# A change to a kernel

A Trainium2 kernel in Tile. Each change is traced through the code before it is run; then its result is given, and at the end why.

## The reference

~~~python
import numpy as np
import jax
import jax.numpy as jnp
def _softmax(x, axis=-1):
    return jax.nn.softmax(x, axis=axis)
def _gelu(x):
    return jax.nn.gelu(x, approximate=True)
def _silu(x):
    return jax.nn.silu(x)
def _sigmoid(x):
    return jax.nn.sigmoid(x)
def _layernorm(x, axis=-1, eps=1e-5):
    m = jnp.mean(x, axis=axis, keepdims=True)
    v = jnp.var(x, axis=axis, keepdims=True)
    return (x - m) / jnp.sqrt(v + eps)
def _scatter_add(tgt, idx, src, axis=0):
    return tgt.at[idx].add(src)
def _segment_sum(src, seg, n):
    return jax.ops.segment_sum(src, seg, n)
kernel_name = 'mk_adj_resnorm_d2_adj_512_ea45e1'
def setup_inputs(seed: int = 0):
    np.random.seed(seed)
    _w = jnp.asarray
    def _rec_inputs():
        import jax
        import jax.numpy as jnp
        _gk = jax.random.key(seed)
        x = -0.0005207 + 1.001 * jax.random.normal(jax.random.fold_in(_gk, 1), (3327, 512), jnp.float32)
        _a = jax.random.bernoulli(jax.random.fold_in(_gk, 2), 0.00120228, (3327, 3327))
        _a = jnp.logical_or(_a, jnp.swapaxes(_a, -1, -2))
        _a = jnp.logical_or(_a, jnp.eye(3327, dtype=bool))
        _af = _a.astype(jnp.float32)
        adj = _af
        return x, adj
    x, adj = _rec_inputs()
    def _L0_gnn_setup():
        import jax, jax.numpy as jnp
        import numpy as np
        N, F, H, FO = (4096, 512, 4, 128)
        NEG_INF = -10000000000.0
        LRELU_ALPHA = 0.2
        key = jax.random.key(seed)
        k_x, k_a, k_w, k_as, k_an = jax.random.split(key, 5)
        X = jax.random.normal(k_x, (N, F), dtype=jnp.float32)
        A = (jax.random.uniform(k_a, (N, N)) < 0.01).astype(jnp.float32)
        A = jnp.minimum(A + jnp.eye(N, dtype=jnp.float32), 1.0)
        W = jax.random.normal(k_w, (H, F, FO), dtype=jnp.float32) * 0.05
        b = jnp.zeros((H, FO), dtype=jnp.float32)
        a_self = jax.random.normal(k_as, (H, FO), dtype=jnp.float32) * 0.05
        a_neigh = jax.random.normal(k_an, (H, FO), dtype=jnp.float32) * 0.05
        return {'X': X, 'A': A, 'W': W, 'b': b, 'a_self': a_self, 'a_neigh': a_neigh}
    _L0_gnn_all = _L0_gnn_setup()
    _L0_gnn_in = {k: v for k, v in _L0_gnn_all.items() if k in ('W', 'b', 'a_self', 'a_neigh', )}
    del _L0_gnn_all
    def _L1_gnn_setup():
        import jax, jax.numpy as jnp
        import numpy as np
        N = 6144
        D_IN = 512
        D_OUT = 512
        DENSITY = 0.005
        key = jax.random.key(seed)
        ks = jax.random.split(key, 12)
        x = jax.random.normal(ks[0], (N, D_IN), dtype=jnp.float32)
        adj_a = (jax.random.uniform(ks[1], (N, N)) < DENSITY).astype(jnp.float32)
        adj_b = (jax.random.uniform(ks[2], (N, N)) < DENSITY).astype(jnp.float32)
        W_sa = jax.random.normal(ks[3], (D_IN, D_OUT), dtype=jnp.float32) * (1.414 / np.sqrt(D_IN + D_OUT))
        a_sa = jax.random.normal(ks[4], (1, 2 * D_OUT), dtype=jnp.float32) * (1.414 / np.sqrt(1 + 2 * D_OUT))
        stdv = 1.0 / np.sqrt(D_OUT)
        W_gcnb = jax.random.uniform(ks[5], (D_IN, D_OUT), minval=-stdv, maxval=stdv, dtype=jnp.float32)
        b_gcnb = jax.random.uniform(ks[6], (D_OUT,), minval=-stdv, maxval=stdv, dtype=jnp.float32)
        s = 1.0 / np.sqrt(2 * D_IN)
        Wa = jax.random.uniform(ks[7], (1, 2 * D_IN), minval=-s, maxval=s, dtype=jnp.float32)
        ba = jax.random.uniform(ks[8], (1,), minval=-s, maxval=s, dtype=jnp.float32)
        Wb = jax.random.uniform(ks[9], (1, 2 * D_IN), minval=-s, maxval=s, dtype=jnp.float32)
        bb = jax.random.uniform(ks[10], (1,), minval=-s, maxval=s, dtype=jnp.float32)
        return {'x': x, 'adj_a': adj_a, 'adj_b': adj_b, 'W_sa': W_sa, 'a_sa': a_sa, 'W_gcnb': W_gcnb, 'b_gcnb': b_gcnb, 'Wa': Wa, 'ba': ba, 'Wb': Wb, 'bb': bb}
    _L1_gnn_all = _L1_gnn_setup()
    _L1_gnn_in = {k: v for k, v in _L1_gnn_all.items() if k in ('W_sa', 'a_sa', 'W_gcnb', 'b_gcnb', 'Wa', 'ba', 'Wb', 'bb', )}
    del _L1_gnn_all
    return {
        "x": x,
        "adj": adj,
        "L0_gnn_W": _L0_gnn_in["W"],
        "L0_gnn_b": _L0_gnn_in["b"],
        "L0_gnn_a_self": _L0_gnn_in["a_self"],
        "L0_gnn_a_neigh": _L0_gnn_in["a_neigh"],
        "L1_gnn_W_sa": _L1_gnn_in["W_sa"],
        "L1_gnn_a_sa": _L1_gnn_in["a_sa"],
        "L1_gnn_W_gcnb": _L1_gnn_in["W_gcnb"],
        "L1_gnn_b_gcnb": _L1_gnn_in["b_gcnb"],
        "L1_gnn_Wa": _L1_gnn_in["Wa"],
        "L1_gnn_ba": _L1_gnn_in["ba"],
        "L1_gnn_Wb": _L1_gnn_in["Wb"],
        "L1_gnn_bb": _L1_gnn_in["bb"],
    }
def reference(x, adj, L0_gnn_W, L0_gnn_b, L0_gnn_a_self, L0_gnn_a_neigh, L1_gnn_W_sa, L1_gnn_a_sa, L1_gnn_W_gcnb, L1_gnn_b_gcnb, L1_gnn_Wa, L1_gnn_ba, L1_gnn_Wb, L1_gnn_bb):
    import jax
    import jax.numpy as jnp
    def _L0_gnn_ref(X, A, W, b, a_self, a_neigh):
        import jax, jax.numpy as jnp
        import numpy as np
        N, F, H, FO = (4096, 512, 4, 128)
        NEG_INF = -10000000000.0
        LRELU_ALPHA = 0.2
        feats = jnp.einsum('nf,hfo->hno', X, W)
        e_s = jnp.einsum('hno,ho->hn', feats, a_self)
        e_n = jnp.einsum('hno,ho->hn', feats, a_neigh)
        logits = e_s[:, :, None] + e_n[:, None, :]
        logits = jnp.where(logits > 0, logits, LRELU_ALPHA * logits)
        logits = logits + NEG_INF * (1.0 - A)[None, :, :]
        attn = jax.nn.softmax(logits, axis=-1)
        out = jnp.einsum('hnm,hmo->hno', attn, feats)
        out = out + b[:, None, :]
        out = jnp.transpose(out, (1, 0, 2)).reshape(X.shape[0], -1)
        return jax.nn.relu(out)
    def _L1_gnn_ref(x, adj_a, adj_b, W_sa, a_sa, W_gcnb, b_gcnb, Wa, ba, Wb, bb):
        import jax, jax.numpy as jnp
        import numpy as np
        N = 6144
        D_IN = 512
        D_OUT = 512
        DENSITY = 0.005
        type_sum_a = adj_a @ x
        type_sum_b = adj_b @ x
        attn_a = jax.nn.sigmoid(jnp.concatenate([type_sum_a, x], axis=1) @ Wa.T + ba)
        attn_b = jax.nn.sigmoid(jnp.concatenate([type_sum_b, x], axis=1) @ Wb.T + bb)
        h = x @ W_sa
        Hd = h.shape[1]
        s_left = h @ a_sa[0, :Hd]
        s_right = h @ a_sa[0, Hd:]
        scores = s_left[:, None] + s_right[None, :]
        e = jnp.where(adj_a != 0, jnp.exp(-jax.nn.leaky_relu(scores, 0.01)), 0.0)
        attn = e / (jnp.sum(e, axis=1, keepdims=True) + 1e-05)
        x_a = attn @ h
        x_b = adj_b @ (x @ W_gcnb) + b_gcnb
        return jax.nn.sigmoid(attn_a * x_a + attn_b * x_b)
    x = _layernorm(x + _L0_gnn_ref(x, adj, L0_gnn_W, L0_gnn_b, L0_gnn_a_self, L0_gnn_a_neigh), axis=-1)
    x = _layernorm(x + _L1_gnn_ref(x, adj, adj, L1_gnn_W_sa, L1_gnn_a_sa, L1_gnn_W_gcnb, L1_gnn_b_gcnb, L1_gnn_Wa, L1_gnn_ba, L1_gnn_Wb, L1_gnn_bb), axis=-1)
    return x
~~~

## The kernel

This version passes the check below. Parts that the changes do not touch are left out, as marked.

~~~python
from contextlib import ExitStack
import concourse.bass as bass
import concourse.tile as tile
from concourse import mybir
from concourse.masks import make_identity
from concourse._compat import with_exitstack
F32 = mybir.dt.float32
AF = mybir.ActivationFunctionType
ALU = mybir.AluOpType
AX = mybir.AxisListType
PSUM = bass.MemoryType.PSUM
P = 128
LN_EPS = 1e-5
I32 = mybir.dt.int32
BF16 = mybir.dt.bfloat16
BIG = 1e30
# ... lines 17 to 23 stand in the diff
U = 6
GB = 7
AT = 12
NCOL = 8
GRP = 4
CH = 512
def halves_of(nt):
    return [
        [m0 + 4 * c + s for s in range(4) for c in range(4) if m0 + 4 * c + s < m1] for m0, m1 in ((0, 16), (16, nt))
    ]
def pairs_of(nt):
    ms = sum(halves_of(nt), [])
    return list(zip(ms[::2], ms[1::2]))
def row_bcast(src, n, offset=0):
    return bass.AP(tensor=src.tensor, offset=src.offset + offset, ap=[[0, P], [1, n]])
# ... lines 39 to 44 left out
def top8(nc, pool, dst, src, width, tag, i):
    for r in range(S // 8):
        nc.vector.max(dst[:, 8 * r : 8 * r + 8], src)
        if 8 * (r + 1) < S:
            rest = pool.tile([P, width], F32, tag=f"top{tag}", name=f"top{tag}{i}_{r}", bufs=2)
            nc.vector.match_replace(rest, dst[:, 8 * r : 8 * r + 8], src, 0.0)
            src = rest
@with_exitstack
def sparse_pass(
    ctx: ExitStack,
    tc: tile.TileContext,
    flag: bass.AP,
    x: bass.AP,
    xB: bass.AP,
# ... lines 59 to 64 stand in the diff
    a_neigh: bass.AP,
    W_sa: bass.AP,
    a_sa: bass.AP,
    W_g: bass.AP,
    b_g: bass.AP,
    Wa: bass.AP,
    ba: bass.AP,
    Wb: bass.AP,
    bb: bass.AP,
    out: bass.AP,
):
    nc = tc.nc
    N, F = out.shape
    NP = x.shape[0]
    H, FO = a_self.shape
    KT = F // P
    NT = NP // P
    assert len(CAPS) == NT == sum(NG) and NP == N + 1
    HC = F // 2 + H
    ROW = F + 2 * H
    chunks = list(range(0, NP, CH))
    T0 = (0, NG[0])
    ctx.enter_context(tc.manual_schedule())
    const = ctx.enter_context(tc.tile_pool(name="const", bufs=1))
# ... lines 89 to 94 stand in the diff
            out=dst, out_offset=bass.IndirectOffsetOnAxis(ap=rows, axis=0), in_=src, in_offset=None,
            bounds_check=last, oob_is_err=last is None,
        ).ins
        tc.declare_no_dep(put, group=group, reason="their rows are disjoint")
        tc.add_to_no_dep_group(group, put)
        nc.gpsimd.nop(nofuse=True)
    x1a = ctx.enter_context(tc.tile_pool(name="x1a", bufs=1))
    x1 = [x1a.tile([P, NG[0], ROW], F32, name="x1a"), None]
    srt = [const.tile([P, n, LW], I32, name=f"srt{i}") for i, n in enumerate(NG)]
    ident = const.tile([P, P], F32, name="ident")
    ones = const.tile([P, P], F32, name="ones")
# ... lines 106 to 121 stand in the diff
    p0 = tc.alloc_tile_pool(name="p0", bufs=1, side="right")
    psl = tc.alloc_tile_pool(name="psl", bufs=1, space=PSUM, side="right")
    pj = tc.alloc_tile_pool(name="pj", bufs=1, side="left")
    psf = tc.alloc_tile_pool(name="psf", bufs=2, space=PSUM, side="left")
    w0 = pj.tile([P, KT, 2, HC], F32, name="w0")
    nc.sync.dma_start(w0, W0)
    a_rows = []
    for s, a in enumerate((a_neigh, a_self)):
        a_row = pj.tile([P, F], F32, name=f"a_row{s}")
        nc.scalar.dma_start(a_row, row_bcast(a, F))
        a_rows.append(a_row)
    xcs = {}
    def load_x(i):
        if i < len(chunks):
            cw = min(CH, NP - chunks[i])
            xc = xcs[i] = pj.tile([P, KT, CH], F32, tag="xc", name=f"xc{i}", bufs=3)
            nc.sync.dma_start(xc[:, :, :cw], xB[i] if cw == CH else xL)
    halves = halves_of(NT)
    loaded = {}
    def load_adj(i):
        cw = min(CH, NP - chunks[i])
        for q, (a, b) in enumerate(pairs_of(NT)):
            at = p0.tile([P, 2, CH], F32, tag="at", name=f"at{i}_{a}", bufs=AT)
            nc.sync.dma_start(at[:, :, :cw], adjB[i, q] if cw == CH else adjL[q])
# ... lines 146 to 151 left out
    for s in range(2):
        a_row = pj.tile([P, F], F32, name=f"asa_row{s}")
        nc.scalar.dma_start(a_row, row_bcast(a_sa, F, s * F))
        asa_rows.append(a_row)
    load_x(1)
    for i in range(len(chunks)):
        load_adj(i)
        load_x(i + 2)
    nc.vector.memset(ones, 1.0)
    make_identity(nc, ident)
    pow2 = p0.tile([P, 4, 32], BF16, name="pow2")
    nc.gpsimd.memset(pow2, 0.0)
    pq = p0.tile([P, 8], I32, name="pq")
    nc.gpsimd.iota(pq, pattern=[[-16, 8]], base=0, channel_multiplier=1)
    inside = p0.tile([P, 8], F32, name="inside")
    nc.vector.tensor_scalar(inside, pq, 0, None, ALU.is_ge)
    upto = p0.tile([P, 8], F32, name="upto")
    nc.vector.tensor_scalar(upto, pq, 15, None, ALU.is_le)
    nc.vector.tensor_mul(inside, inside, upto)
    nc.vector.tensor_scalar(inside, inside, 256.0, None, ALU.mult)
    nc.vector.tensor_scalar(pq, pq, 127, None, ALU.add)
# ... lines 173 to 178 stand in the diff
    )
    NM = max(NG)
    degs = p0.tile([P, ND, NM], F32, name="degs")
    nc.gpsimd.iota(
        degs, pattern=[[-1, ND], [0, NM]], base=ND - 1, channel_multiplier=0,
        allow_small_or_imprecise_dtypes=True,
    )
    before = p0.tile([P, P], F32, name="before")
    nc.gpsimd.memset(before, 1.0)
    nc.gpsimd.affine_select(
        before, before, pattern=[[1, P]], compare_op=ALU.is_gt, fill=0.0, base=0, channel_multiplier=-1
    )
    all1 = p0.tile([P, ND * NM], F32, name="all1")
# ... lines 192 to 198 stand in the diff
            (nc.vector, nc.gpsimd)[s].tensor_mul(
                prod,
                w0[:, :, hh, 0 : 2 * FO].rearrange("p k (h o) -> p k h o", h=2),
                a_rows[s][:, hh * 2 * FO : (hh + 1) * 2 * FO]
                .rearrange("p (k h o) -> p k h o", k=1, h=2)
                .to_broadcast([P, KT, 2, FO]),
            )
            nc.vector.tensor_reduce(w0[:, :, s, 2 * FO + 2 * hh : 2 * FO + 2 * hh + 2], prod, AX.X, ALU.add)
    zrow = p0.tile([1, ROW], F32, name="zrow")
    nc.gpsimd.memset(zrow, 0.0)
    nc.gpsimd.memset(zrow[:, F : F + 1], BIG)
    nc.gpsimd.dma_start(table1[N:NP, :], zrow)
# ... lines 211 to 219 stand in the diff
            for s in range(2):
                src = w[0:1, s * F : (s + 1) * F].rearrange("o (k p) -> p (o k)", p=P)
# ... lines 222 to 227 stand in the diff
    for s in range(2):
        for k in range(KT):
# ... lines 230 to 235 stand in the diff
        xc = xcs[i]
        o = t * P - chunks[i]
        pf = psf.tile([P, 2, 512], F32, tag="pf", name=f"pf{t}")
        for k, hh in ((k, hh) for hh in range(2) for k in range(KT)):
            nc.tensor.matmul(
                pf[:, hh, :HC], xc[:, k, o : o + P], w0[:, k, hh, :], start=(k == 0), stop=(k == KT - 1)
            )
# ... lines 243 to 249 stand in the diff
    widths = [32 * ((len(ms) + 3) // 4) for ms in halves]
    vs, pvs, ents, cands, codes_left = {}, {}, {}, {}, {}
    def span(i):
# ... lines 253 to 259 stand in the diff
            for m in ms:
                c, s = (m - 16 * half) // 4, (m - 16 * half) % 4
                nc.tensor.matmul(
# ... lines 263 to 268 stand in the diff
            )
    def turn_codes(i):
        for j in range(span(i)[1]):
            if j % 2 == 0:
                two = psl.tile([P, 2, 2 * P], F32, tag="pv", name=f"pv{i}_{j}", bufs=2)
            pv = pvs[i, j] = two[:, j % 2, :]
            for half, w in enumerate(widths):
                nc.tensor.transpose(
                    pv[:, half * P : half * P + w], vs[i][:w, half, j * P : (j + 1) * P], ident[:w, :w]
                )
    def top_codes(i):
        ent = ents[i] = p0.tile([P, 4, S], F32, tag="ent", name=f"ent{i}", bufs=2)
        for j in range(span(i)[1]):
            top8(nc, p0, ent[:, j, :], pvs[i, j][:, : P + widths[1]], P + widths[1], "v", f"{i}_{j}")
    def decode(i):
        _, nt, _, _ = span(i)
        ent = ents[i]
        bn = p0.tile([P, 4, S], I32, tag="bn", name=f"bn{i}")
        nc.vector.tensor_copy(bn[:, :nt], ent[:, :nt])
        nc.vector.tensor_scalar(bn[:, :nt], bn[:, :nt], 255, None, ALU.bitwise_and)
        code = codes_left[i] = p0.tile([P, 4, S], F32, tag="code", name=f"code{i}")
        nc.vector.tensor_sub(code[:, :nt], ent[:, :nt], bn[:, :nt])
        cand = cands[i] = p0.tile([P, 4, LEVELS, S], F32, tag="cand", name=f"cand{i}")
        bit = p0.tile([P, 4, S], F32, tag="bit", name=f"bit{i}")
        for lv in range(LEVELS):
            nc.vector.tensor_scalar(
                bit[:, :nt].bitcast(I32), code[:, :nt].bitcast(I32), 0x7F800000, None, ALU.bitwise_and
            )
            nc.vector.tensor_add(cand[:, :nt, lv, :], bit[:, :nt], bn[:, :nt])
            nc.vector.tensor_sub(code[:, :nt], code[:, :nt], bit[:, :nt])
    def pick(i):
        t0, nt, g, l0 = span(i)
        nc.vector.tensor_reduce(ovf[:, t0 : t0 + nt, 0], codes_left[i][:, :nt], AX.X, ALU.max)
        nc.vector.tensor_scalar(ovf[:, t0 : t0 + nt, 1], ents[i][:, :nt, S - 1], -255.0, None, ALU.add)
        key = p0.tile([P, 4, S], F32, tag="key", name=f"key{i}")
        for j in range(nt):
            top8(nc, p0, key[:, j, :], cands[i][:, j].rearrange("p l s -> p (l s)"), LEVELS * S, "c", t0 + j)
        nc.vector.tensor_scalar(ovf[:, t0 : t0 + nt, 2], key[:, :nt, S - 1], -255.0, None, ALU.add)
        some = p0.tile([P, 4, S], F32, tag="some", name=f"some{i}")
        nc.vector.tensor_scalar(some[:, :nt], key[:, :nt], 255.5, None, ALU.is_gt)
        nc.vector.tensor_reduce(deg[g][:, l0 : l0 + nt], some[:, :nt], AX.X, ALU.add)
        low = p0.tile([P, 4, S], I32, tag="low", name=f"low{i}")
        nc.vector.tensor_copy(low[:, :nt], key[:, :nt])
        nc.vector.tensor_scalar(low[:, :nt], low[:, :nt], 255, 4, ALU.bitwise_and, ALU.logical_shift_left)
        nc.vector.tensor_scalar(
            key[:, :nt].bitcast(I32), key[:, :nt].bitcast(I32), 23, None, ALU.logical_shift_right
        )
        nc.vector.tensor_add(low[:, :nt], low[:, :nt], key[:, :nt].bitcast(I32))
# ... lines 317 to 323 stand in the diff
        oh = p0.tile([P, ND * NM], F32, tag="oh", name=f"oh{g}")[:, : ND * n]
        nc.vector.tensor_tensor(
            oh.rearrange("p (v t) -> p v t", v=ND), degs[:, :, :n],
            deg[g].rearrange("p (o t) -> p o t", o=1).to_broadcast([P, ND, n]), ALU.is_equal,
        )
        hot[g] = oh
    def rank_b(g):
        n = NG[g]
# ... lines 332 to 337 left out
        tots = p0.tile([P, ND * NM], F32, tag="tots", name=f"tots{g}")[:, :w]
        nc.vector.tensor_copy(tots, tot[:, :w])
        cum = p0.tile([P, ND * NM], F32, tag="cum", name=f"cum{g}")[:, :w]
        nc.vector.tensor_tensor_scan(cum, all1[:, :w], tots, 0.0, ALU.mult, ALU.add)
# ... lines 342 to 344 left out
        rk = p0.tile([P, NM], F32, tag="rk", name=f"rk{g}")
        nc.vector.tensor_reduce(rk[:, :n], cum.rearrange("p (v t) -> p t v", v=ND), AX.X, ALU.add)
        ranki = p0.tile([P, NM], I32, tag="ranki", name=f"ranki{g}", bufs=2)
# ... lines 348 to 354 left out
    def sort(g, ranki, queue):
        put = lambda t: scatter(f"lists{g}", lists[g][:, :], ranki[:, t : t + 1], st[:, T0[g] + t, :])
        tasks.extend(lambda t=t: put(t) for t in range(NG[g]))
        tasks.append(lambda: queue.dma_start(srt[g], lists[g].rearrange("(t p) w -> p t w", p=P)))
        if g == 0:
            tasks.extend(lambda j=j: own_x(j) for j in range(NG[0]))
    def own_x(j):
        nc.gpsimd.indirect_dma_start(
            out=row1(j)[:, 0:F], out_offset=None, in_=x, in_offset=bass.IndirectOffsetOnAxis(ap=own(j), axis=0)
# ... lines 364 to 381 stand in the diff
            t = next(ts, None)
            if t is not None:
                features(t)
                later(3)
    NC0 = NG[0] * P // CH
    assert NG[0] * P % CH == 0
    more(3)
    rankis = [None, None]
    for i in range(len(chunks)):
# ... lines 391 to 397 left out
        decode(i)
        pick(i)
        if i == NC0 - 1:
# ... lines 401 to 406 stand in the diff
    pj.release()
    gp = ctx.enter_context(tc.tile_pool(name="gp", bufs=1))
# ... lines 409 to 427 stand in the diff
        nc.vector.bn_stats(st6, y)
        nc.vector.bn_aggr(mv, st6)
    def rsqrt(pool, mv, n, tag):
# ... lines 431 to 436 left out
        nc.vector.tensor_scalar(r.bitcast(I32), t.bitcast(I32), -1.0, float(0x5F3759DF), ALU.mult, ALU.add)
        for _ in range(3):
            nc.vector.tensor_mul(t, r, r)
            nc.vector.scalar_tensor_tensor(t, t, -0.5, v, ALU.mult, ALU.mult)
            nc.vector.scalar_tensor_tensor(r, t, 1.5, r, ALU.add, ALU.mult)
        nc.vector.scalar_tensor_tensor(d, mv[:, :n, 0], -1.0, r, ALU.mult, ALU.mult)
        return r, d
    class Norm:
# ... lines 445 to 447 left out
        def add(self, k, y):
            if self.mv is None:
# ... lines 450 to 455 left out
            self.first, self.mv = k + 1, None
            return done
    first = list(range(NG[0]))
# ... lines 459 to 477 stand in the diff
        nc.vector.tensor_mul(w[:, :c], w[:, :c], den.to_broadcast([P, c, H]))
    def attend(j):
# ... lines 480 to 488 stand in the diff
                else:
# ... lines 490 to 496 stand in the diff
        for k in range(KT):
            nc.tensor.transpose(pt[:, k, :], row1(j)[:, k * P : (k + 1) * P], ident)
    def columns2(j):
        xt1 = m0.tile([P, KT, P], F32, tag="xt1", name=f"xt1_{j}")
        nc.scalar.copy(xt1, turned[j])
        pcol = psx.tile([P, NCOL], F32, tag="pcol", name=f"pcol{j}", bufs=2)
        for k in range(KT):
            nc.tensor.matmul(pcol, xt1[:, k, :], v1[:, k, :], start=(k == 0), stop=(k == KT - 1))
        turned[j] = pcol
    def columns3(j):
        nc.vector.tensor_copy(row1(j)[:, F : F + NCOL], turned[j])
    def publish(j, scale, shift):
        row = row1(j)[:, 0:F]
        nc.scalar.activation(row, row, AF.Identity, scale=scale, bias=shift)
        col = row1(j)[:, F : F + NCOL]
        t = m0.tile([P, NCOL], F32, tag="shifted", name=f"shifted{j}")
        nc.vector.scalar_tensor_tensor(t, v1sum, shift, bias8, ALU.mult, ALU.add)
        nc.vector.scalar_tensor_tensor(col, col, scale, t, ALU.mult, ALU.add)
        scatter("table1", table1[:, :], own(j), row1(j), N - 1)
    AHEAD = 3
    for i in range(AHEAD):
        got[order0[i]] = gather(table0, order0[i])
    sort(1, rankis[1], nc.sync)
    later(len(tasks))
    psl.release()
# ... lines 522 to 527 stand in the diff
        nc.tensor.matmul(psum, ones, v1[:, k, :], start=(k == 0), stop=(k == KT - 1))
    nc.vector.tensor_copy(v1sum, psum)
    norm = Norm(m0, "n0", {3, 7, 11, 15, 19, 22, 23, 24, 25})
    weigh_a(order0[0])
    weigh_b(order0[0])
    ready = [[], []]
# ... lines 534 to 541 stand in the diff
        ready = [ready[1], []]
        if 2 <= i < NT + 2:
            columns2(order0[i - 2])
        if i < NT:
            attend(order0[i])
# ... lines 547 to 553 stand in the diff
                k0, scale, shift = done
                ready[1] = [
                    (order0[k], scale[:, k - k0 : k - k0 + 1], shift[:, k - k0 : k - k0 + 1]) for k in range(k0, i)
# ... lines 557 to 565 left out
    m1 = ctx.enter_context(tc.tile_pool(name="m1", bufs=2))
# ... lines 567 to 571 left out
    by_len = sorted(range(NT), key=lambda j: CAPS[j])
# ... lines 573 to 576 left out
    while short or long:
        order += long[:1] + short[:1]
        short, long = short[1:], long[1:]
# ... lines 580 to 593 stand in the diff
        nc.vector.tensor_add(gate[:, 0:2], gate[:, 4:6], row1(j)[:, F + 4 : F + 6])
        for i in range(1, len(got[j])):
# ... lines 596 to 610 stand in the diff
                    left -= 1
# ... lines 612 to 634 stand in the diff
                elif s0 + i not in two:
                    single.append(g[:, i, 0:F])
        if not sums_of_two:
            plain[j] = ps.tile([P, F], F32, tag="acc", name=f"acc1_{j}", bufs=2)
# ... lines 639 to 645 stand in the diff
        src = sums[j] if half == 0 else zs[j, "sp"]
        pt = (ps, ps1)[half].tile([P, KT, P], F32, tag="pt", name=f"pt{half}_{j}")
        for k in range(KT):
            nc.tensor.transpose(pt[:, k, :], src[:, k * P : (k + 1) * P], ident)
        sT = zs[j, half] = m1.tile([P, KT, P], F32, tag=f"sT{half}", name=f"sT{half}_{j}")
        nc.scalar.copy(sT, pt)
# ... lines 652 to 658 left out
    norm = Norm(m1, "n1", ends)
    at_ = lambda i: order[i] if 0 <= i < NT else None
    for i in range(3):
        got[at_(i)] = gather(table1, at_(i))
# ... lines 663 to 666 left out
    for i in range(NT + 3):
        j, j1, jp, jpp = at_(i), at_(i + 1), at_(i - 1), at_(i - 2)
        if at_(i + 3) is not None:
            got[at_(i + 3)] = gather(table1, at_(i + 3))
        if jp is not None:
            sp = zs[jp, "sp"] = m1.tile([P, F], F32, tag="sp", name=f"sp{jp}")
            nc.scalar.activation(sp, plain[jp], AF.Copy, scale=gates[jp][:, 1:2])
            turn(jp, 0)
            turn(jp, 1)
        if j is not None:
            plain_sum(j, False)
            weighted(j, 0)
        if jpp is not None:
            za = zs[jpp] = m1.tile([P, F], F32, tag="za", name=f"za{jpp}", bufs=GRP + 3)
            nc.vector.scalar_tensor_tensor(za, bias_g, gates[jpp][:, 1:2], proj[jpp], ALU.mult, ALU.add)
            nc.scalar.activation(za, za, AF.Tanh, scale=0.5)
        if jp is not None:
            project(jp, 0)
        if j is not None:
            plain_sum(j, True)
            weighted(j, 1)
        if jp is not None:
# ... lines 689 to 691 left out
        if ready:
            k0, scale, shift = ready
# ... lines 694 to 729 left out
):
    nc = tc.nc
    N, F = x.shape
    H, _, FO = W0.shape
    KT = F // P
    NT = (N + P - 1) // P
# ... lines 736 to 750 left out
    const = ctx.enter_context(tc.tile_pool(name="const", bufs=1))
    ident = const.tile([P, P], F32, name="ident")
# ... lines 753 to 774 left out
    def normalise(pool, t0, tiles, stats):
        nt = len(tiles)
# ... lines 777 to 791 left out
    with tc.tile_pool(name="feats", bufs=1) as feats_pool:
        feats = feats_pool.tile([P, NT, F], F32, name="feats")
        with tc.tile_pool(name="p0", bufs=1) as p0, tc.tile_pool(name="p0s", bufs=2) as p0s, tc.tile_pool(
            name="p0ps", bufs=2, space=PSUM
        ) as ps0:
# ... lines 797 to 809 left out
            for c0 in range(0, N, CH):
# ... lines 811 to 813 left out
                for t in range(c0 // P, (c0 + cw + P - 1) // P):
                    r, o = rows(t), t * P - c0
                    pe = ps0.tile([P, 2 * H], F32, tag="pe", name=f"pe{t}")
                    pf = ps0.tile([P, F], F32, tag="pf", name=f"pf{t}")
# ... lines 818 to 832 left out
            MC = (N + NC3 - 1) // NC3
            for t in range(NT):
                r = rows(t)
                for c in range(NC3):
                    m0, mw = c * MC, min(MC, N - c * MC)
# ... lines 838 to 846 left out
            es = ecol[:, :, 0:H]
# ... lines 848 to 855 left out
        NB, G = 512, 4
        with tc.tile_pool(name="m0", bufs=2) as m0p, tc.tile_pool(name="m0o", bufs=1, space=PSUM) as pso, tc.tile_pool(
# ... lines 858 to 930 left out
    hg = ctx.enter_context(tc.tile_pool(name="hg", bufs=1))
    hf = hg.tile([P, NT, F], F32, name="hf")
    gf = hg.tile([P, NT, F], F32, name="gf")
    NCOL = 6
    pc = hg.tile([P, NT, NCOL], F32, name="pc")
# ... lines 936 to 938 left out
    with tc.tile_pool(name="p1", bufs=1) as p1, tc.tile_pool(name="p1s", bufs=2) as p1s, tc.tile_pool(
        name="p1ps", bufs=2, space=PSUM
    ) as ps1:
# ... lines 942 to 945 left out
        v1 = p1.tile([P, KT, NCOL], F32, name="v1")
# ... lines 947 to 981 left out
    NB = NJ * P
    with tc.tile_pool(name="m1", bufs=2) as m1p, tc.tile_pool(name="m1o", bufs=1, space=PSUM) as pso, tc.tile_pool(
        name="m1t", bufs=2, space=PSUM
    ) as pst:
        for n0 in range(0, N, NB):
# ... lines 987 to 995 left out
            acc = m1p.tile([P, 3, NB], F32, tag="acc", name=f"acc{n0}", bufs=1)
            nc.gpsimd.memset(acc, 0.0)
            pa = [pso.tile([P, F], F32, tag=f"pa{j}", name=f"pa{j}_{n0}") for j in range(len(tiles))]
            pb = [pso.tile([P, F], F32, tag=f"pb{j}", name=f"pb{j}_{n0}") for j in range(len(tiles))]
            for t0, g in groups(G):
                at = m1p.tile([P, G, NB], F32, tag="at", name=f"at{n0}_{t0}")
                load_adjT(at, t0, g, n0, nw)
                for t in range(t0, t0 + g):
# ... lines 1004 to 1010 left out
                    nc.vector.tensor_scalar(mb[:r, :nw], a, 0.0, -BIG, ALU.is_equal, ALU.mult)
# ... lines 1012 to 1014 left out
                    for j, tn in enumerate(tiles):
                        c = slice(j * P, j * P + rows(tn))
                        nc.tensor.matmul(pa[j][: rows(tn)], e[:r, c], hf[:r, t, :], start=first, stop=last)
                        nc.tensor.matmul(
                            pb[j][: rows(tn)], at[:r, t - t0, c], gf[:r, t, :], start=first, stop=last
                        )
                    nc.vector.tensor_add(acc[:r, 0, :nw], acc[:r, 0, :nw], ev)
                    for i in range(2):
                        nc.vector.scalar_tensor_tensor(
                            acc[:r, 1 + i, :nw], a, pc[:r, t, 2 + i : 3 + i], acc[:r, 1 + i, :nw], ALU.mult, ALU.add
                        )
            stats = m1p.tile([P, 4, 2], F32, tag="stats", name=f"stats1_{n0}")
            for j, t in enumerate(tiles):
                r = rows(t)
                pd = pst.tile([P, 3], F32, tag="pt", name=f"pd1_{t}")
                for i in range(3):
                    nc.tensor.matmul(
                        pd[:r, i : i + 1], acc[:, i, j * P : j * P + r], ones[:, 0:1], start=True, stop=True
                    )
                gate = m1p.tile([P, 4], F32, tag="gate", name=f"gate{t}")
                for i in range(2):
                    nc.scalar.activation(
                        gate[:r, i : i + 1], pd[:r, 1 + i : 2 + i], AF.Sigmoid, bias=gbias[:r, t, i : i + 1]
                    )
                nc.vector.tensor_scalar_add(gate[:r, 2:3], pd[:r, 0:1], 1e-5)
                nc.vector.reciprocal(gate[:r, 2:3], gate[:r, 2:3])
                nc.vector.tensor_mul(gate[:r, 3:4], gate[:r, 0:1], gate[:r, 2:3])
                za = m1p.tile([P, F], F32, tag="za", name=f"za{t}")
                zb = m1p.tile([P, F], F32, tag="zb", name=f"zb{t}")
                nc.scalar.activation(za[:r], pa[j][:r], AF.Copy, scale=gate[:r, 3:4])
                nc.vector.tensor_add(zb[:r], pb[j][:r], bias_g[:r])
                nc.vector.scalar_tensor_tensor(za[:r], zb[:r], gate[:r, 1:2], za[:r], ALU.mult, ALU.add)
# ... lines 1047 to 1049 left out
                st6 = m1p.tile([P, 6], F32, tag="st6", name=f"st6b_{t}")
                nc.vector.bn_stats(st6[:r], y)
                nc.vector.bn_aggr(stats[:r, j, :], st6[:r])
            normalise(m1p, f"b{n0}", tiles, stats)
# ... lines 1054 to 1064 stand in the diff
    import numpy as np
    F = x.shape[1]
    pad = -x.shape[0] % P
    xp = np.pad(x, [(0, pad), (0, 0)])
    NP = xp.shape[0]
    full = NP // CH * CH
    xt = xp.reshape(NP, F // P, P).transpose(2, 1, 0)
    at = np.pad(adj, [(0, pad), (0, pad)]).T.reshape(NP // P, P, NP)
    at = at[np.array(pairs_of(NP // P))].transpose(0, 2, 1, 3)
    H, _, FO = W0.shape
    w = W0.reshape(2, H // 2, F // P, P, FO).transpose(3, 2, 0, 1, 4).reshape(P, F // P, 2, H // 2 * FO)
    return {
        "x": xp,
        "xT": x.T,
        "xB": np.stack([xt[:, :, c : c + CH] for c in range(0, full, CH)]),
        "xL": xt[:, :, full:],
        "adj": adj,
# ... lines 1082 to 1087 stand in the diff
_INS = {
    "b0": "L0_gnn_b",
    "a_self": "L0_gnn_a_self",
    "a_neigh": "L0_gnn_a_neigh",
# ... lines 1092 to 1100 left out
def kernel(**inputs):
    import numpy as np
# ... lines 1103 to 1105 left out
    laid = laid_out(*(np.asarray(inputs[name]) for name in ("x", "adj", "L0_gnn_W")))
    laid.update((name, np.asarray(inputs[source])) for name, source in _INS.items())
    arrays, args = {}, {}
    for name, a in laid.items():
        a = np.ascontiguousarray(a)
        arrays[f"in_{name}"] = a
        args[name] = nc.dram_tensor(f"in_{name}", a.shape, mybir.dt.from_np(a.dtype), kind="ExternalInput").ap()
    shape = np.asarray(inputs["x"]).shape
    out = nc.dram_tensor("out_0", shape, F32, kind="ExternalOutput").ap()
    with tile.TileContext(nc) as tc:
        gat_then_gated_gnn(tc, *args.values(), out)
    return run_bass_kernel_spmd(nc, [arrays], core_ids=[0]).results[0]["out_0"]
~~~

## The check

Each version is built for the chip and then run in the instruction-level simulator with its race detector on. The run must end, and the outputs must be finite and agree with the reference within bounds. A version can fail by a data race, a semaphore race, a deadlock, NaN or inf, wrong values, a read of memory that it has not written, or a refusal by the build. The simulator fills memory that was never written with NaN and refuses most reads of bytes that still belong to an earlier tile. Tile gives a tile its slot at its first write; tiles of one tag take their slots in the order in which the code first writes them, while other ready work may be reordered; a deadlock over slots is found when the kernel is built.

## Change 1, to the kernel above

~~~diff
--- before.py
+++ after.py
@@ -17,7 +17,7 @@
 NEG = 1e10
 NG = (12, 14)
 S = 24
-CAPS = (23, 14, 12, 11, 10, 10, 9, 9, 8, 7, 7, 6) + (23, 14, 12, 12, 11, 10, 10, 9, 9, 8, 8, 7, 6, 5)
+CAPS = (22, 12, 11, 10, 9, 9, 8, 8, 7, 6, 6, 5) + (22, 13, 11, 10, 10, 9, 9, 8, 8, 7, 7, 6, 5, 4)
 LW = 32
 ND = 25
 LEVELS = 4
@@ -59,6 +59,8 @@
     xL: bass.AP,
     adjB: bass.AP,
     adjL: bass.AP,
+    diag: bass.AP,
+    xo: bass.AP,
     W0: bass.AP,
     b0: bass.AP,
     a_self: bass.AP,
@@ -89,6 +91,7 @@
     dram = ctx.enter_context(tc.tile_pool(name="dram", bufs=1, space=bass.MemoryType.DRAM))
     table0 = dram.tile([NP, ROW], F32, name="table0")
     table1 = dram.tile([NP, ROW], F32, name="table1")
+    own1 = dram.tile([NG[1] * P, 2, ROW], F32, name="own1")
     lists = [dram.tile([n * P, LW], I32, name=f"lists{i}") for i, n in enumerate(NG)]
     def scatter(group, dst, rows, src, last=None):
         put = nc.gpsimd.indirect_dma_start(
@@ -106,16 +109,15 @@
     bias0 = const.tile([P, F], F32, name="bias0")
     bias_g = const.tile([P, F], F32, name="bias_g")
     bias8 = const.tile([P, NCOL], F32, name="bias8")
-    over = const.tile([P, NT, S], F32, name="over")
-    valid = const.tile([P, NT, S], F32, name="valid")
     ovf = const.tile([P, NT, 3], F32, name="ovf")
     v1 = const.tile([P, KT, NCOL], F32, name="v1")
     v1sum = const.tile([P, NCOL], F32, name="v1sum")
+    selves = const.tile([P, NT], F32, name="selves")
     def place(j):
         return (0, j) if j < NG[0] else (1, j - NG[0])
     def own(j):
         g, i = place(j)
-        return srt[g][:, i, S : S + 1]
+        return srt[g][:, i, 0:1]
     def row1(j):
         g, i = place(j)
         return x1[g][:, i, :]
@@ -173,6 +175,8 @@
     nc.vector.tensor_scalar(pq, pq, 23, None, ALU.logical_shift_left)
     for s in range(4):
         nc.vector.tensor_mul(pow2[:, s, 8 * s : 8 * s + 8], inside, pq.bitcast(F32))
+    less1 = p0.tile([P, P], BF16, name="less1")
+    nc.vector.tensor_scalar(less1, ident, -1.0, None, ALU.mult)
     blk = p0.tile([P, 2], F32, name="blk")
     nc.gpsimd.iota(
         blk, pattern=[[P, 2]], base=0, channel_multiplier=1, allow_small_or_imprecise_dtypes=True
@@ -192,7 +196,9 @@
     nc.gpsimd.memset(all1, 1.0)
     st = p0.tile([P, NT, LW], I32, name="st")
     nc.gpsimd.memset(st, 0)
-    nc.gpsimd.iota(st[:, :, S], pattern=[[P, NT]], base=0, channel_multiplier=1)
+    nc.gpsimd.iota(st[:, :, 0], pattern=[[P, NT]], base=0, channel_multiplier=1)
+    for g, n in enumerate(NG):
+        nc.gpsimd.iota(st[:, T0[g] : T0[g] + n, S + 1], pattern=[[P, n]], base=0, channel_multiplier=1)
     for s in range(2):
         for hh in range(2):
             prod = pj.tile([P, KT, 2, FO], F32, tag="prod", name=f"prod{s}_{hh}", bufs=4)
@@ -211,9 +217,6 @@
     nrow = p0.tile([1, ROW], F32, name="nrow")
     nc.gpsimd.memset(nrow, 0.0)
     nc.gpsimd.memset(nrow[:, F : F + H], -BIG)
-    nc.gpsimd.memset(over, 0.0)
-    for j, c in enumerate(CAPS):
-        nc.gpsimd.memset(over[:, j, c:S], 1.0)
     nc.gpsimd.memset(v1, 0.0)
     with nc.allow_non_contiguous_dma(reason="four vectors of 512, onto partitions"):
         for i, w in enumerate((Wa, Wb)):
@@ -222,6 +225,7 @@
                 nc.gpsimd.dma_start(v1[:, :, 3 * s + 1 + i], src)
     nc.gpsimd.dma_start(bias0, row_bcast(b0, F))
     nc.gpsimd.dma_start(bias_g, row_bcast(b_g, F))
+    nc.gpsimd.dma_start(selves, diag)
     nc.gpsimd.memset(bias8, 0.0)
     nc.gpsimd.dma_start(bias8[:, 4:5], row_bcast(ba, 1))
     nc.gpsimd.dma_start(bias8[:, 5:6], row_bcast(bb, 1))
@@ -230,6 +234,8 @@
             prod = pj.tile([P, F], F32, tag="prod1", name=f"sprod{s}_{k}", bufs=2)
             nc.gpsimd.tensor_mul(prod, wsa0[:, k], asa_rows[s])
             nc.vector.tensor_reduce(v1[:, k, 3 - 3 * s : 4 - 3 * s], prod, AX.X, ALU.add)
+    nc.gpsimd.tensor_add(v1[:, :, 4:6], v1[:, :, 4:6], v1[:, :, 1:3])
+    nc.gpsimd.tensor_add(v1[:, :, 6], v1[:, :, 0], v1[:, :, 3])
     deg = [p0.tile([P, n], F32, name=f"deg{i}") for i, n in enumerate(NG)]
     def features(t):
         i = t * P // CH
@@ -243,7 +249,7 @@
         row = pj.tile([P, ROW], F32, tag="row", name=f"row{t}", bufs=4)
         nc.scalar.copy(row[:, 0:F].rearrange("p (h o) -> p h o", h=2), pf[:, :, 0 : F // 2])
         nc.scalar.copy(row[:, F:ROW].rearrange("p (h o) -> p h o", h=2), pf[:, :, F // 2 : HC])
-        nc.scalar.copy(st[:, t, S + 1 : S + 1 + H].bitcast(F32), pf[:, 1, F // 2 : HC])
+        nc.scalar.copy(st[:, t, S + 2 : S + 2 + H].bitcast(F32), pf[:, 1, F // 2 : HC])
         nc.gpsimd.dma_start(table0[t * P : (t + 1) * P, :], row)
         if t == NT - 1:
             nc.gpsimd.dma_start(table0[N:NP, F : F + H], nrow[:, F : F + H])
@@ -253,7 +259,7 @@
         t0 = chunks[i] // P
         return (t0, min(CH, NP - chunks[i]) // P, *place(t0))
     def make_codes(i):
-        nt = span(i)[1]
+        own0, nt = span(i)[:2]
         v = vs[i] = p0.tile([P, 2, CH], F32, tag="v", name=f"v{i}", bufs=2)
         for half, ms in enumerate(halves):
             pc = psl.tile([P, CH], F32, tag=f"pc{half}", name=f"pc{half}_{i}")
@@ -263,6 +269,11 @@
                     pc[32 * c : 32 * c + 32, : nt * P], pow2[:, s, :], loaded[i, m],
                     start=(s == 0), stop=(m + 1 not in ms or s == 3),
                 )
+                if s == 0 and own0 // 4 == m // 4:
+                    for j in range(nt):
+                        nc.tensor.matmul(
+                            pc[32 * c : 32 * c + 32, j * P : (j + 1) * P], pow2[:, j, :], less1, start=False, stop=False
+                        )
             w = widths[half]
             nc.scalar.activation(
                 v[:w, half, : nt * P], pc[:w, : nt * P], AF.Identity, bias=blk[:w, half : half + 1]
@@ -317,7 +328,7 @@
         nc.vector.scalar_tensor_tensor(
             some[:, :nt], low[:, :nt], float(-135 - N), some[:, :nt], ALU.add, ALU.mult
         )
-        nc.vector.tensor_scalar(st[:, t0 : t0 + nt, 0:S], some[:, :nt], float(N), None, ALU.add)
+        nc.vector.tensor_scalar(st[:, t0 : t0 + nt, 1 : S + 1], some[:, :nt], float(N), None, ALU.add)
     hot = {}
     def rank_a(g):
         n = NG[g]
@@ -364,18 +375,18 @@
         )
     def covered():
         for g, n in enumerate(NG):
-            nc.vector.tensor_scalar(valid[:, T0[g] : T0[g] + n, :], srt[g][:, :, 0:S], N, None, ALU.is_lt)
+            nc.vector.tensor_scalar(valid[:, T0[g] : T0[g] + n, :], srt[g][:, :, 1 : S + 1], N, None, ALU.is_lt)
         bad = m0.tile([P, 4], F32, name="bad")
         nc.vector.tensor_reduce(bad[:, 0:1], ovf, AX.XY, ALU.max)
         nc.vector.tensor_scalar(bad[:, 0:1], bad[:, 0:1], 0.0, None, ALU.is_gt)
         nc.vector.tensor_mul(over, over, valid)
         nc.vector.tensor_reduce(bad[:, 1:2], over, AX.XY, ALU.max)
-        nc.vector.tensor_reduce(bad[:, 2:3], valid[:, :, 0], AX.X, ALU.add)
-        nc.vector.tensor_scalar(bad[:, 2:3], bad[:, 2:3], -1.0, float(NT), ALU.mult, ALU.add)
+        nc.vector.tensor_scalar(selves, selves, 1.0, None, ALU.not_equal)
+        nc.vector.tensor_reduce(bad[:, 2:3], selves, AX.X, ALU.max)
         nc.vector.tensor_reduce(bad[:, 3:4], bad[:, 0:3], AX.X, ALU.add)
         pb = psx.tile([P, NCOL], F32, tag="pcol", name="pbad", bufs=2)
         nc.tensor.matmul(pb[:, 0:1], ones, bad[:, 3:4], start=True, stop=True)
-        nc.vector.tensor_scalar(flag, pb[0:1, 0:1], -1.0, None, ALU.add)
+        nc.vector.tensor_copy(flag, pb[0:1, 0:1])
     ts = iter(range(NT))
     def more(n):
         for _ in range(n):
@@ -401,6 +412,8 @@
             rank_a(0)
         more(4)
     later(len(tasks))
+    nc.sync.dma_start(own1[:, 0, :], xo)
+    nc.sync.dma_start(own1[:, 1, :], table0[NG[0] * P : NP, :])
     rank_a(1)
     rankis[1] = rank_b(1)
     psf.release()
@@ -409,19 +422,30 @@
     m0 = ctx.enter_context(tc.tile_pool(name="m0", bufs=2))
     ps = ctx.enter_context(tc.tile_pool(name="ps", bufs=1, space=PSUM))
     def gather(table, j):
-        n = (CAPS[j] + U - 1) // U
-        w = (CAPS[j] + n - 1) // n
         g, i = place(j)
+        ahead = 0 if table is table1 else 1 + g
+        n = (CAPS[j] + ahead + U - 1) // U
+        w = (CAPS[j] + ahead + n - 1) // n
         got = []
-        for s0 in range(0, CAPS[j], w):
-            m = min(w, CAPS[j] - s0)
+        for q0 in range(0, CAPS[j] + ahead, w):
+            m = min(w, CAPS[j] + ahead - q0)
             buf = gp.tile([P, U, ROW], F32, tag="g", name=f"g_{nc.next_id()}", bufs=GB)
-            for s in range(s0, s0 + m):
+            for q in range(q0, q0 + m):
+                s = q - ahead + 1
+                if ahead == 2 and q < 2:
+                    if q == 0:
+                        nc.gpsimd.indirect_dma_start(
+                            out=buf[:, 0:2, :].rearrange("p t w -> p (t w)"), out_offset=None,
+                            in_=own1.rearrange("n t w -> n (t w)"),
+                            in_offset=bass.IndirectOffsetOnAxis(ap=srt[g][:, i, S + 1 : S + 2], axis=0),
+                        )
+                    continue
                 nc.gpsimd.indirect_dma_start(
-                    out=buf[:, s - s0, :], out_offset=None, in_=table[:, :],
+                    out=buf[:, q - q0, :], out_offset=None, in_=table[:, :],
                     in_offset=bass.IndirectOffsetOnAxis(ap=srt[g][:, i, s : s + 1], axis=0),
                 )
-            got.append((s0, m, buf))
+            o = 1 if ahead == 2 and q0 == 0 else 0
+            got.append((q0 + o - ahead + 1, m - o, buf, o))
         return got
     def stats(pool, y, mv):
         st6 = pool.tile([P, 6], F32, tag="st6", name=f"st6_{nc.next_id()}")
@@ -459,19 +483,19 @@
     order0 = first[-2:][::-1] + first[:-2] + list(range(NG[0], NT))
     got, ws, accs = {}, {}, {}
     def weigh_a(j):
-        c = CAPS[j]
+        c = CAPS[j] + 1
         g, i = place(j)
-        w = ws[j] = m0.tile([P, S, H], F32, tag="w", name=f"w{j}", bufs=3)
-        es = srt[g][:, i : i + 1, S + 1 : S + 1 + H].bitcast(F32)
-        for s0, n, buf in got[j]:
-            nc.vector.tensor_add(w[:, s0 : s0 + n, :], buf[:, :n, F : F + H], es.to_broadcast([P, n, H]))
+        w = ws[j] = m0.tile([P, S + 1, H], F32, tag="w", name=f"w{j}", bufs=3)
+        es = srt[g][:, i : i + 1, S + 2 : S + 2 + H].bitcast(F32)
+        for s0, n, buf, o in got[j]:
+            nc.vector.tensor_add(w[:, s0 : s0 + n, :], buf[:, o : o + n, F : F + H], es.to_broadcast([P, n, H]))
         nc.vector.scalar_tensor_tensor(w[:, :c], w[:, :c], 0.2, w[:, :c], ALU.mult, ALU.max)
         mx = m0.tile([P, 1, H], F32, tag="mx", name=f"mx{j}")
         nc.vector.tensor_reduce(mx[:, 0, :], w[:, :c].rearrange("p s h -> p h s"), AX.X, ALU.max)
         nc.vector.tensor_sub(w[:, :c], w[:, :c], mx.to_broadcast([P, c, H]))
         nc.scalar.activation(w[:, :c], w[:, :c], AF.Exp)
     def weigh_b(j):
-        c, w = CAPS[j], ws[j]
+        c, w = CAPS[j] + 1, ws[j]
         den = m0.tile([P, 1, H], F32, tag="den", name=f"den{j}")
         nc.vector.tensor_reduce(den[:, 0, :], w[:, :c].rearrange("p s h -> p h s"), AX.X, ALU.add)
         nc.vector.reciprocal(den, den)
@@ -480,9 +504,9 @@
         w = ws[j]
         acc = accs[j] = ps.tile([P, F], F32, tag="acc", name=f"acc{j}", bufs=2)
         nc.tensor.matmul(acc, ident, bias0, start=True, stop=False)
-        for s0, n, buf in got[j]:
+        for s0, n, buf, o in got[j]:
             for s in range(s0, s0 + n):
-                gv = buf[:, s - s0, 0:F].rearrange("p (h o) -> p h o", h=H)
+                gv = buf[:, o + s - s0, 0:F].rearrange("p (h o) -> p h o", h=H)
                 if s % 3 == 2:
                     for h in range(H):
                         nc.scalar.activation(gv[:, h, :], gv[:, h, :], AF.Copy, scale=w[:, s, h : h + 1])
@@ -490,7 +514,7 @@
                     nc.vector.tensor_tensor(
                         gv, gv, w[:, s, :].rearrange("p (h o) -> p h o", o=1).to_broadcast([P, H, FO]), ALU.mult
                     )
-                nc.tensor.matmul(acc, ident, buf[:, s - s0, 0:F], start=False, stop=(s == CAPS[j] - 1))
+                nc.tensor.matmul(acc, ident, buf[:, o + s - s0, 0:F], start=False, stop=(s == CAPS[j]))
     turned = {}
     def columns1(j):
         pt = turned[j] = psx.tile([P, KT, P], F32, tag="pt", name=f"x1t{j}", bufs=2)
@@ -522,6 +546,11 @@
     p0.release()
     x1b = ctx.enter_context(tc.tile_pool(name="x1b", bufs=1, side="right"))
     x1[1] = x1b.tile([P, NG[1], ROW], F32, name="x1b")
+    over = x1b.tile([P, NT, S], F32, name="over")
+    valid = x1b.tile([P, NT, S], F32, name="valid")
+    nc.vector.memset(over, 0.0)
+    for j, c in enumerate(CAPS):
+        nc.vector.memset(over[:, j, c:S], 1.0)
     psx = tc.alloc_tile_pool(name="psx", bufs=1, space=PSUM, side="right")
     psum = psx.tile([P, NCOL], F32, tag="pcol", name="pv1sum", bufs=2)
     for k in range(KT):
@@ -534,8 +563,6 @@
     for i in range(NT + 3):
         if i + AHEAD < NT:
             j = order0[i + AHEAD]
-            if j >= NG[0]:
-                own_x(j)
             got[j] = gather(table0, j)
         for args in ready[0]:
             publish(*args)
@@ -547,7 +574,8 @@
         if 0 < i <= NT:
             j = order0[i - 1]
             y = row1(j)[:, 0:F]
-            nc.vector.scalar_tensor_tensor(y, accs[j], 0.0, y, ALU.max, ALU.add)
+            xj = y if j < NG[0] else got[j][0][2][:, 0, 0:F]
+            nc.vector.scalar_tensor_tensor(y, accs[j], 0.0, xj, ALU.max, ALU.add)
             columns1(j)
             done = norm.add(i - 1, y)
             if done:
@@ -580,14 +608,15 @@
     order += last
     ew, gates, sums, plain, proj, zs = {}, {}, {}, {}, {}, {}
     def weights_a(j):
-        c = CAPS[j]
-        e = ew[j] = m1.tile([P, S], F32, tag="e", name=f"e{j}", bufs=3)
+        c = CAPS[j] + 1
+        e = ew[j] = m1.tile([P, S + 1], F32, tag="e", name=f"e{j}", bufs=3)
         gate = gates[j] = m1.tile([P, 12], F32, tag="gate", name=f"gate{j}", bufs=5)
-        for s0, n, g in got[j]:
+        nc.scalar.copy(e[:, 0:1], row1(j)[:, F + 6 : F + 7])
+        for s0, n, g, _ in got[j]:
             nc.vector.tensor_scalar(e[:, s0 : s0 + n], g[:, :n, F], row1(j)[:, F + 3 : F + 4], None, ALU.add)
         nc.vector.scalar_tensor_tensor(e[:, :c], e[:, :c], 0.01, e[:, :c], ALU.mult, ALU.max)
         nc.scalar.activation(e[:, :c], e[:, :c], AF.Exp, scale=-1.0, accum_out=gate[:, 2:3])
-        for i, (s0, n, g) in enumerate(got[j]):
+        for i, (s0, n, g, _) in enumerate(got[j]):
             nc.vector.tensor_reduce(
                 gate[:, 4 + 2 * i : 6 + 2 * i], g[:, :n, F + 1 : F + 3].rearrange("p s i -> p i s"), AX.X, ALU.add
             )
@@ -596,15 +625,15 @@
             nc.vector.tensor_add(gate[:, 0:2], gate[:, 0:2], gate[:, 4 + 2 * i : 6 + 2 * i])
         nc.scalar.activation(gate[:, 0:2], gate[:, 0:2], AF.Tanh, scale=0.5)
     def weights_b(j):
-        c, e, gate = CAPS[j], ew[j], gates[j]
+        c, e, gate = CAPS[j] + 1, ew[j], gates[j]
         nc.vector.tensor_scalar(gate[:, 2:3], gate[:, 2:3], 1e-5, None, ALU.add)
         nc.vector.tensor_scalar(gate[:, 0:2], gate[:, 0:2], 0.5, 0.5, ALU.mult, ALU.add)
         nc.vector.reciprocal(gate[:, 2:3], gate[:, 2:3])
         nc.vector.tensor_scalar(e[:, :c], e[:, :c], gate[:, 2:3], gate[:, 0:1], ALU.mult, ALU.mult)
     def paired(j):
-        left = 4 + (CAPS[j] >= 14)
+        left = 4 + (CAPS[j] >= 13)
         got_ = set()
-        for s0, n, g in got[j]:
+        for s0, n, g, _ in got[j]:
             for i in range(0, n - 1, 2):
                 if left:
                     got_.add(s0 + i)
@@ -612,23 +641,22 @@
         return got_
     def scaled_first(j):
         sw = sums[j] = m1.tile([P, F], F32, tag="sw", name=f"sw{j}")
-        nc.scalar.activation(sw, got[j][0][2][:, 0, 0:F], AF.Copy, scale=ew[j][:, 0:1])
+        nc.scalar.activation(sw, row1(j)[:, 0:F], AF.Copy, scale=ew[j][:, 0:1])
     def weighted(j, part):
         e, sw, two = ew[j], sums[j], paired(j)
         cut = max(two) + 2
-        for s0, n, g in got[j]:
+        for s0, n, g, _ in got[j]:
             for i in range(n):
                 s = s0 + i
                 if (s < cut) != (part == 0):
                     continue
-                if s:
-                    nc.vector.scalar_tensor_tensor(sw, g[:, i, 0:F], e[:, s : s + 1], sw, ALU.mult, ALU.add)
+                nc.vector.scalar_tensor_tensor(sw, g[:, i, 0:F], e[:, s : s + 1], sw, ALU.mult, ALU.add)
                 if s - 1 in two:
                     nc.vector.tensor_add(g[:, i, 0:F], g[:, i - 1, 0:F], g[:, i, 0:F])
     def plain_sum(j, sums_of_two):
         two = paired(j)
-        single, double = [], []
-        for s0, n, g in got[j]:
+        single, double = [row1(j)[:, 0:F]], []
+        for s0, n, g, _ in got[j]:
             for i in range(n):
                 if s0 + i - 1 in two:
                     double.append(g[:, i, 0:F])
@@ -639,7 +667,7 @@
         rows = double if sums_of_two else single
         for i, row in enumerate(rows):
             nc.tensor.matmul(
-                plain[j], ident, row, start=((not single or not sums_of_two) and i == 0),
+                plain[j], ident, row, start=(not sums_of_two and i == 0),
                 stop=(sums_of_two and i == len(rows) - 1),
             )
     def turn(j, half):
@@ -1054,11 +1082,11 @@
             for t in tiles:
                 r = rows(t)
                 nc.gpsimd.dma_start(out[t * P : t * P + r, :], x1[:r, t, :])
-def gat_then_gated_gnn(tc, x, xT, xB, xL, adj, adjT, adjB, adjL, W0, W0B, b0, a_self, a_neigh, *rest):
+def gat_then_gated_gnn(tc, x, xT, xB, xL, adj, adjT, adjB, adjL, diag, xo, W0, W0B, b0, a_self, a_neigh, *rest):
     N = adj.shape[0]
     with tc.tile_pool(name="flag", bufs=1) as pool:
         flag = pool.tile([1, 1], I32, name="flag")
-        sparse_pass(tc, flag, x, xB, xL, adjB, adjL, W0B, b0, a_self, a_neigh, *rest)
+        sparse_pass(tc, flag, x, xB, xL, adjB, adjL, diag, xo, W0B, b0, a_self, a_neigh, *rest)
         with tc.If(tc.nc.values_load(flag[0:1, 0:1]) > 0):
             dense_pass(tc, x[:N], xT, adj, adjT, W0, b0, a_self, a_neigh, *rest)
 def laid_out(x, adj, W0):
@@ -1082,6 +1110,8 @@
         "adjT": adj.T,
         "adjB": np.stack([at[:, :, :, c : c + CH] for c in range(0, full, CH)]),
         "adjL": at[:, :, :, full:],
+        "diag": np.pad(np.diagonal(adj), (0, pad), constant_values=1).reshape(NP // P, P).T,
+        "xo": np.pad(xp[NG[0] * P :], [(0, 0), (0, NCOL)]),
         "W0": W0,
         "W0B": np.pad(w, [(0, 0), (0, 0), (0, 0), (0, H)]),
     }
~~~

### Trace

1. Hunks in order:
   - `CAPS` now counts neighbours without self.
   - `diag` and `xo` inputs are added, and a DRAM tile `own1` [1792, 2, 520].
   - `over` and `valid` leave `const`; `selves` enters; `own(j)` reads column 0.
   - `less1` (BF16) is added in `p0`.
   - `st` columns move: own id 0, neighbours 1..24, local rank source 25, e_self 26..29.
   - `v1` columns 4:6 and 6 gain gpsimd adds.
   - `make_codes` gains `-I` matmuls into `pc`.
   - `covered` changes; two sync DMAs fill `own1`; `gather` gains `ahead` and `o`.
   - `weigh_a/b` and `attend` run over CAPS+1; `over/valid` go to `x1b`; the residual reads `xj`.
   - The second layer takes its self term from `row1(j)`. The host adds `diag` and `xo`.

2. `CAPS` lengths are 12 and 14, sum 26 = NT (3328/128), so the assert holds. Two caps fall by 2 instead of 1 (14→12 in group 0, 12→10 in group 1). If a node exceeds its cap, `over*valid` is 1 and the flag sends the run to `dense_pass`, which uses `adj` and needs no caps. No wrong value follows either way.

3. Columns of `st`: `memset 0`, iota on column 0, iota on column S+1 = 25, `pick` writes 1..24, `features` writes 26..29, below LW = 32. No overlap. The second iota restarts at 0 for each group, giving p + 128t, at most 1791 in group 1, inside `own1`'s 1792 rows.

4. Does removing the diagonal hit the right element? The printed `m` is `m0+4c+s`. For chunk i, own0 = 4i; the condition `s == 0 and own0 // 4 == m // 4` selects m = own0. Each j subtracts `pow2[:, j, :]` on columns j*128.., which are the weights that tile m = own0+j uses with s = j. Chunk 0: half 0, c 0. Chunk 4: own0 = 16, half 1, c 0. Last chunk: own0 = 24, c 2, nt = 2, j = 0 and 1. All match.

5. Could the start flag lose the subtraction? For a given quadrant, m with s = 0 issues `start=True` over all nt*P columns, then the `-I` matmuls come with start=False. The PSUM page of the Trainium skill states the clear covers the bank on the quadrants written, so another c's start leaves quadrant c alone. The later s = 1..3 accumulate. Stop for m = 24 is False because 25 is in `ms`, so no added matmul follows the group's stop. `less1` is [128,128] BF16 from SBUF, output 32 partitions at 32c: legal. Powers of two scaled by 256 stay exact.

6. The pad column 3327 has adj zero, so the subtraction leaves a negative code in one block. The other blocks hold their block number, below 255. There are 208 candidates and 24 places, so the negative entry never reaches `ents`; the row gets 24 sentinels. `ovf` stays at or below zero there.

7. Flag: previously one pad row gave a count of 1, removed by -1.0. Now `diag` pads with 1, `not_equal` gives 0, and `tensor_copy` to I32 gives 0. VectorE reading PSUM is legal. `selves` is filled from a [128, 26] array by the gpsimd DMA before the read. Closed.

8. `v1`: columns 0 and 3 are the right and left score vectors, 1:3 neighbour gates, 4:6 self gates. Both adds follow every writer in the code, so column 6 is right+left and 4:6 includes the self row of the adjacency sum. `v1sum` is formed afterwards, and `publish` applies scale and shift to all eight columns with `bias8[6]` = 0. Column 6 is a correct self score.

9. Is table0 complete when `own1` copies it? `more(3)` plus seven `more(4)` permits 31 calls, above 26, so all feature writes and `nrow` precede the sync read in the code, and Tile tracks the DRAM tile. Shapes: `xo` is [1792, 520]; `table0[1536:3328]` is [1792, 520]. Both halves are written before any group 1 gather. The indirect read's row is 1040 elements, equal to `buf[:, 0:2, :]`.

10. `gather` by hand.
    - Tile 0, table0: ahead 1, 23 entries, n = 4, w = 6; s = q, so self is s = 0; tuples (0,6),(6,6),(12,6),(18,5).
    - Tile 12: ahead 2, 24 entries, w = 6; the first buffer holds x in slot 0, self in 1, s = 1..4 in 2..5; tuple (0,5,buf,1), next s0 = 5.
    - Tile 25: 6 entries, tuple (0,5,buf,1).
    - table1: s0 = 1 through CAPS.

    All fit U = 6, and `w` of 25 slots covers 23. `attend` stops at s == CAPS, the last one issued.

11. Is slot 0's x altered before `xj`? `attend` scales only `o + s - s0` ≥ 1, so slot 0 is intact. Group 0 still uses `own_x`.

12. Slot deadlock: `xj` keeps got[j][0] into the next iteration, after `attend` of the next tile. Could that next gather wait for this buffer? Worst pair: tile 12 takes 4 buffers, tile 13 (13+2 = 15 entries) takes 3, total 7 = GB. Tile 13's last buffer is the seventh counting tile 12's first, so it does not need that release. Later pairs are 3+3 (11+2 = 13 entries for tile 14) or fewer. The gathers further ahead wait on gpsimd, while the vector engine needs only those already issued. Where `weigh_a` for the next tile stands is in left-out lines; it needs the same next gather if it is one ahead.

13. Space: `over` and `valid` are 2*26*24*4 = 4992 bytes, taken from `const` and added to `x1b`, so the later phase grows by `selves` (104) and a few small rows; `p0` adds 256 while `const` shrinks. The total cannot be formed from the printed lines. The memsets write `over` before `covered` can read it, and `covered` itself writes `valid` before reading it, provided it runs after `x1b`, as its use of `psx` requires.

14. Second layer: `e[:, 0:1]` comes from column F+6, the gathers fill 1..CAPS, and the accumulated sum has CAPS+1 terms; sentinels carry BIG and give zero. `scaled_first` uses e[0] with `row1`, and `weighted` now adds every s ≥ 1. Pairs start at s0 ≥ 1, and cut = max(two)+2 covers each pair sum before `plain_sum(j, True)`. `single` is never empty, so start falls on the row1 matmul; `double` is never empty at CAPS ≥ 4, so stop occurs. `gate` needs 4+2*4 = 12 columns, present.

15. Host order diag, xo, W0, W0B matches the signature. `row1(j)` is published before it is read and, the pad row apart, differs from table1's row in nothing.

16. No fault was met. The riskiest new access is the held first buffer of tile 12 read by `xj`; it closes with 4 + 3 = 7 against `GB = 7`. What remains is the unseen place of `weigh_a` and the small space growth. The forecast is a pass.

Verdict before the run: it passes the check (chance of passing: 85 in 100).

### Result

The version passed the check. It also gave the right result on a Trainium2 chip.

## Why change 1 passed

A near version produced NaN or inf:

~~~text
NonfiniteError: table0_66 has 1024 nan elements, 0.7692307692307693% of the runs that the gather moves
~~~

From that version to this one (the hunks that bear on the fault; 8 others are left out):

~~~diff
--- before.py
+++ after.py
@@ -89,7 +90,7 @@
     const = ctx.enter_context(tc.tile_pool(name="const", bufs=1))
     dram = ctx.enter_context(tc.tile_pool(name="dram", bufs=1, space=bass.MemoryType.DRAM))
-    table0 = dram.tile([NP, 2, ROW], F32, name="table0")
-    table1 = dram.tile([NP, 2, ROW], F32, name="table1")
-    rows_of = lambda table: table.rearrange("n t w -> (n t) w")
+    table0 = dram.tile([NP, ROW], F32, name="table0")
+    table1 = dram.tile([NP, ROW], F32, name="table1")
+    own1 = dram.tile([NG[1] * P, 2, ROW], F32, name="own1")
     lists = [dram.tile([n * P, LW], I32, name=f"lists{i}") for i, n in enumerate(NG)]
     def scatter(group, dst, rows, src, last=None):
@@ -159,5 +160,4 @@
         load_adj(i)
         load_x(i + 2)
-    nc.sync.dma_start(table0[NG[0] * P : NP, 0, 0:F], x[NG[0] * P : NP, :])
     nc.vector.memset(ones, 1.0)
     make_identity(nc, ident)
@@ -250,7 +251,7 @@
         nc.scalar.copy(row[:, F:ROW].rearrange("p (h o) -> p h o", h=2), pf[:, :, F // 2 : HC])
         nc.scalar.copy(st[:, t, S + 2 : S + 2 + H].bitcast(F32), pf[:, 1, F // 2 : HC])
-        nc.gpsimd.dma_start(table0[t * P : (t + 1) * P, 1, :], row)
+        nc.gpsimd.dma_start(table0[t * P : (t + 1) * P, :], row)
         if t == NT - 1:
-            nc.gpsimd.dma_start(table0[N:NP, 1, F : F + H], nrow[:, F : F + H])
+            nc.gpsimd.dma_start(table0[N:NP, F : F + H], nrow[:, F : F + H])
     widths = [32 * ((len(ms) + 3) // 4) for ms in halves]
     vs, pvs, ents, cands, codes_left = {}, {}, {}, {}, {}
@@ -416,4 +413,6 @@
         more(4)
     later(len(tasks))
+    nc.sync.dma_start(own1[:, 0, :], xo)
+    nc.sync.dma_start(own1[:, 1, :], table0[NG[0] * P : NP, :])
     rank_a(1)
     rankis[1] = rank_b(1)
@@ -438,10 +437,10 @@
                         nc.gpsimd.indirect_dma_start(
                             out=buf[:, 0:2, :].rearrange("p t w -> p (t w)"), out_offset=None,
-                            in_=table.rearrange("n t w -> n (t w)"),
-                            in_offset=bass.IndirectOffsetOnAxis(ap=own(j), axis=0),
+                            in_=own1.rearrange("n t w -> n (t w)"),
+                            in_offset=bass.IndirectOffsetOnAxis(ap=srt[g][:, i, S + 1 : S + 2], axis=0),
                         )
                     continue
                 nc.gpsimd.indirect_dma_start(
-                    out=buf[:, q - q0, :], out_offset=None, in_=rows_of(table),
+                    out=buf[:, q - q0, :], out_offset=None, in_=table[:, :],
                     in_offset=bass.IndirectOffsetOnAxis(ap=srt[g][:, i, s : s + 1], axis=0),
                 )
@@ -1114,4 +1112,5 @@
         "adjL": at[:, :, :, full:],
         "diag": np.pad(np.diagonal(adj), (0, pad), constant_values=1).reshape(NP // P, P).T,
+        "xo": np.pad(xp[NG[0] * P :], [(0, 0), (0, NCOL)]),
         "W0": W0,
         "W0B": np.pad(w, [(0, 0), (0, 0), (0, 0), (0, H)]),
~~~

The place that could break is the two-slot gather for group 1. One indirect read fills `buf[:, 0:2, :]`, so it moves 2 × 520 = 1040 elements per partition, although slot 0 is later used only as `[:, 0, 0:F]`.

In the near version slot 0 of `table0` got only `table0[NG[0] * P : NP, 0, 0:F]`, which leaves 520 - 512 = 8 elements of each row unwritten. Over 128 rows that is 1024 elements, and 1024 / (128 × 1040) = 0.76923%. Both numbers match the message, which names `table0_66`.

Here the host pads those columns: `np.pad(xp[NG[0] * P :], [(0, 0), (0, NCOL)])` is [1792, 520]. `own1[:, 0, :]` takes it whole, and `own1[:, 1, :]` takes full rows of `table0`, written by `features`. The index column S + 1 restarts per group and ends at 1791, inside `own1`.

The deciding rule comes from the check's statement and the message: unwritten memory is NaN, and a gather is tested over all it moves. In the near version no printed line uses the 8 columns as values, so harm on a chip is unlikely; not run.

The trace in hindsight. The forecast was right. Step 9 decided it: `xo` is [1792, 520] and both halves of `own1` are filled before use, though it did not single out the 8 padded columns.

Step 6 is false in "There are 208 candidates": `top8` scans `P + widths[1]` = 128 + 96 = 224 columns, of which 208 belong to real blocks. Its conclusion stands.

Step 16 ranks the held buffer read by `xj` as the riskiest access; the near run failed on the gathered pad columns instead. The 4 + 3 = 7 count is correct.

Step 12 rested partly on the left-out place of `weigh_a`, and step 13 had no full space total. The pass settles both doubts about deadlock and space for this build.

To carry over. When a gather is widened to fetch two adjacent rows at once, compare the full run it moves with the columns each writer fills, including padding that no later instruction uses.
